# A change to a kernel

A Trainium2 kernel in raw Bass. Each change is traced through the code before it is run; then its result is given, and at the end why.

## The inputs

From the reference program:

~~~python
kernel_name = 'mk_cond_seq_d4_seqx_r8_1eba85'
~~~

The reference program's inputs, by name, type and shape:

~~~text
x: float32 [4, 256, 144]
cond_1152: float32 [4, 144]
L0_cond_W_qkv: float32 [144, 432]
L0_cond_b_qkv: float32 [432]
L0_cond_W_proj: float32 [144, 144]
L0_cond_b_proj: float32 [144]
L0_cond_W_fc1: float32 [144, 576]
L0_cond_b_fc1: float32 [576]
L0_cond_W_fc2: float32 [576, 144]
L0_cond_b_fc2: float32 [144]
L0_cond_W_ada: float32 [144, 864]
L0_cond_b_ada: float32 [864]
L1_cond_w_adaln: float32 [144, 864]
L1_cond_b_adaln: float32 [864]
L1_cond_w_qkv: float32 [144, 432]
L1_cond_b_qkv: float32 [432]
L1_cond_w_proj: float32 [144, 144]
L1_cond_b_proj: float32 [144]
L1_cond_w_gate: float32 [144, 4]
L1_cond_w1: float32 [4, 144, 576]
L1_cond_b1: float32 [4, 576]
L1_cond_w2: float32 [4, 576, 144]
L1_cond_b2: float32 [4, 144]
L2_cond_w_mod: float32 [144, 864]
L2_cond_b_mod: float32 [864]
L2_cond_w_qkv: float32 [144, 432]
L2_cond_b_qkv: float32 [432]
L2_cond_g_q: float32 [9]
L2_cond_g_k: float32 [9]
L2_cond_w_proj: float32 [144, 144]
L2_cond_b_proj: float32 [144]
L2_cond_w1: float32 [144, 576]
L2_cond_b1: float32 [576]
L2_cond_w2: float32 [576, 144]
L2_cond_b2: float32 [144]
L3_cond_P: float32 [144, 64]
L3_cond_W: float32 [2016, 144]
L3_cond_b: float32 [2016]
~~~

## The kernel

This version passes the check below. Parts that the changes do not touch are left out, as marked.

~~~python
import concourse.bass as bass
from concourse import mybir
from contextlib import ExitStack
def cond_sequence_kernel(nc, t, out):
    F32 = mybir.dt.float32
    BF16 = mybir.dt.bfloat16
    U32 = mybir.dt.uint32
    ALU = mybir.AluOpType
    ACT = mybir.ActivationFunctionType
    AX = mybir.AxisListType
    B, T, C = 4, 256, 144
    P = 128
    NT = T // P
    CR = C - P
    H, HD = 16, 9
    FF = 4 * C
    FC = FF // P
    FR = FF - FC * P
    NL, NU = 3, 12
    NE = 4
    EXPERTS = [1, NE, 1]
    EPS = 1e-6
    SCALE = float(HD) ** -0.5
    DR = 64
    NSK = DR * (DR - 1) // 2
    SLOTS = 6
    STACKS = 2 * SLOTS
    KS_ROWS = SLOTS * HD
    CH = [96, 96, 72]
    NCH = [2 * C // c for c in CH]
    QKJ = [[(0, 2), (2, 3)], [(0, 2), (2, 3)], [(0, 2), (2, 4)]]
    TAYLOR = 10
    SQUARINGS = 16
    def hidden_chunks(L):
        E = EXPERTS[L]
        groups = []
        for e in range(E):
            groups += [[(e, c, P) for c in range(FC)], [(e, FC, FR)]]
        return groups
    def experts_before(u):
        return sum(EXPERTS[k // B] for k in range(u))
    HG = H // 4
    ND, NA = 3, 2
    SCORES_AT = [(), (0, 1, 2), (3, 4, 5), (6, 7, 8), (9, 10, 11), (12, 13), (14, 15), ()]
    SPREAD_AT = 2
    VALUES_AT = {2: 0, 4: 1, 6: 2}
    DIVIDE_AT = {3: 0, 5: 1, 7: 2}
    def qk_jobs(u):
        return [("qk", u, 0), ("qk", u, 1)]
    def v_jobs(u):
        return [("v", u)] + ([("var", u)] if u // B == 2 else [])
    def spread_jobs(u):
        return [("rs", u, 0), ("rs", u, 1)] if u // B == 2 else []
    def mlp_at(u, g):
        E = EXPERTS[u // B]
        return range(g - 2, g - 1) if 0 <= g - 2 < E else (), range(g - 3, g - 2) if 0 <= g - 3 < E else ()
    def mlp_end(u):
        return 2 + EXPERTS[(u - 1) // B] if u >= 1 else 0
    def norm_at(u):
        return (4, 6) if mlp_end(u) < 4 else (7, 7)
    V_JOBS = [("wt", k) for k in range(8)] + [("vv", k) for k in range(4)] + [("pt",)]
    EXP_JOBS = ([("ut",), ("fro",)] + [("tay", k) for k in range(TAYLOR - 1)] + [("ft",)]
                + [("sq", k) for k in range(SQUARINGS)])
    T_JOBS = ([("vqt",), ("vvt",)] + [(s, k) for k in range(5) for s in ("nn", "tn")] + [("kk",), ("uu",)])
    U_JOBS = [[("gm", 0), ("gm", 1)], [("m", 0), ("m", 1)], [("m", 2), ("m", 3)]]
    def rotation_jobs(u, g):
        if u == 0:
            return V_JOBS[2 * g:2 * g + 1], V_JOBS[2 * g + 1:2 * g + 2]
        if u < B:
            return [], []
        if u == B:
            return [], [("qr", g)]
        if u < 2 * B:
            at = 8 + 16 * (u - B - 1) + 2 * g
            return [("qr", at)], [("qr", at + 1)]
        at = 8 * (u - 2 * B) + g
        basis = T_JOBS[at - 8:at - 7] if at >= 8 else []
        if at < 8:
            basis = [("qr", 56 + at)]
        if at < len(EXP_JOBS):
            return [EXP_JOBS[at]], basis
        at -= len(EXP_JOBS)
        return [], U_JOBS[at] if at < len(U_JOBS) else []
    def y_jobs(b):
        return [("t4", b), ("y", b)]
    d_order = [("ada", 0)]
    for u in range(2):
        d_order += [("t1", u)] + qk_jobs(u) + v_jobs(u)
    d_order += [("ada", 1), ("ada", 2)] + [("gate", L, b) for L in range(NL) for b in range(B)]
    d_order += [("s", 0, h) for h in range(H)] + [("nm", 0), ("t1", 2)] + qk_jobs(2)
    for u in range(NU + 1):
        if u == NU:
            d_order += [job for b in range(B - 1) for job in y_jobs(b)]
        for g in range(H // 2):
            if g == 0 and u + 2 < NU:
                d_order += v_jobs(u + 2)
            for i in range(3):
                if u + 1 < NU:
                    d_order += [("s", u + 1, h) for h in SCORES_AT[g][i:i + 1]]
                if i == 0 and u >= 1:
                    d_order += [("fc2", u - 1, e) for e in mlp_at(u - 1, g)[1]]
                if i == 0 and u < NU:
                    d_order += rotation_jobs(u, g)[0]
            if g == SPREAD_AT and u + 2 < NU:
                d_order += spread_jobs(u + 2)
            if g == 1 and u >= 1:
                d_order += [("t3", u - 1)] + ([("gl", u - 1)] if (u - 1) // B == 1 else [])
            if u < NU:
                d_order += rotation_jobs(u, g)[1]
            if g == H // 2 - 1 and u + 1 < NU:
                d_order += [("nm", u + 1)]
            if u + 3 < NU and g == norm_at(u)[1]:
                d_order += [("t1", u + 3)]
        if u + 3 < NU:
            d_order += qk_jobs(u + 3)
        if u < NU:
            d_order += [("proj", u)]
    d_order += y_jobs(B - 1)
    LN_ORDER = [(1, 0), (1, 1), (1, 2)]
    for u in range(NU):
        LN_ORDER += ([(2, u - 1)] if u >= 1 else []) + ([(1, u + 3)] if u + 3 < NU else [])
    LN_ORDER += [(2, NU - 1)]
    CONSTS = 15 + SQUARINGS
    W_IN = [16 * (8 + (0, 0, 16)[L]) for L in range(NL)]
    M_IN = [16 * (6 * EXPERTS[L] + (0, 2, 0)[L]) for L in range(NL)]
    d_no = {name: n for n, name in enumerate(d_order)}
    a_order = []
    for u in range(NU + 1):
        for g in range(H // 2):
            if u < NU:
                a_order += [("e", u, g)]
            if u >= 1:
                a_order += [("g", u - 1, k) for e in mlp_at(u - 1, g)[0] for k in (2 * e, 2 * e + 1)]
    a_no = {name: n for n, name in enumerate(a_order)}
    ctx = ExitStack()
    with ctx:
        def sb(name, shape, dt=F32):
            return ctx.enter_context(nc.sbuf_tensor(name, shape, dt))
        def sem(name):
            return ctx.enter_context(nc.semaphore(name))
        x = sb("x", [P, B, NT, C])
        xh = sb("xh", [P, NT, C])
        stats = sb("stats", [P, NT, 6])
        mv = sb("mv", [P, NT, 2])
        ve = sb("ve", [P, NT])
        rstd = sb("rstd", [P, NT])
        mhalf = sb("mhalf", [P, 1])
        phalf = sb("phalf", [P, 1])
        hT = sb("hT", [P, T])
        hTr = sb("hTr", [CR + 1, T])
        h2T = sb("h2T", [P, T])
        h2Tr = sb("h2Tr", [CR + 1, T])
        oT = sb("oT", [P, HG, T])
        ob = sb("ob", [P, T])
        rden = sb("rden", [P, T // 32])
        qt = ob
        parts = sb("parts", [96, 3, 4, T], BF16)
        r1 = sb("r1", [96, 4, T])
        qn = r1[0:72]
        qve = sb("qve", [P, T])
        qrs = sb("qrs", [P, T])
        pick = sb("pick", [72, 32])
        spread = sb("spread", [P, 4, 8, HD])
        QS = [sb(f"QS{i}", [KS_ROWS + 1, H, T], BF16) for i in range(2)]
        KS = [sb(f"KS{i}", [KS_ROWS + 1, H, T], BF16) for i in range(2)]
        V = [sb(f"V{i}", [P, NT, H, HD + 1]) for i in range(3)]
        nm = [sb(f"nm{i}", [P, NT, H], BF16) for i in range(2)]
        nmT = sb("nmT", [H, T], BF16)
        NPT = 4
        PT = sb("PT", [P, NPT, 4, T])
        G = sb("G", [P, 2, FC + 1, T])
        tmp = sb("tmp", [P, NT, C])
        acc = sb("acc", [P, NT, C])
        lraw = sb("lraw", [P, NT, NE])
        lg = sb("lg", [P, NT, NE])
        lgm = sb("lgm", [P, NT])
        lge = sb("lge", [P, NT, NE])
        cmpt = sb("cmpt", [P, NT, NE, NE])
        rank = sb("rank", [P, NT, NE])
        cwt = sb("cwt", [P, NT, NE])
        den = sb("den", [P, NT])
        cw = sb("cw", [P, NT, NE])
        cT = sb("cT", [P, B])
        cTr = sb("cTr", [CR, B])
        sT = sb("sT", [P, B])
        sTr = sb("sTr", [CR + 1, B])
        ee = sb("ee", [P, B])
        eer = sb("eer", [CR, B])
        sTb = PT[:, 0, 0:2, :].rearrange("p k t -> p (k t)").rearrange("p (b q) -> p b q", b=B)
        sTrb = PT[0:CR + 1, 1, 0:2, :].rearrange("p k t -> p (k t)").rearrange("p (b q) -> p b q", b=B)
        mod = sb("mod", [P, NL, 6, B])
        modr = sb("modr", [CR, NL, 6, B])
        gates = sb("gates", [P, NL, B, 2, C])
        ident = sb("ident", [P, P])
        identb = sb("identb", [P, P], BF16)
        Wada = sb("Wada", [P, NL, 6 * C])
        Wadar = sb("Wadar", [CR + 1, NL, 6 * C])
        Wqkv = sb("Wqkv", [P, NL, 3 * C])
        Wqkvr = sb("Wqkvr", [CR + 1, NL, 3 * C])
        gm = sb("gm", [P, 2 * H])
        gmr = sb("gmr", [CR + 1, 2 * H])
        Wp = sb("Wp", [P, NL, HG, C])
        W1 = [sb(f"W1_{L}", [P, EXPERTS[L], FF]) for L in range(NL)]
        W1r = [sb(f"W1r_{L}", [CR + 1, EXPERTS[L], FF]) for L in range(NL)]
        W2 = [sb(f"W2_{L}", [P, EXPERTS[L], FC + 1, C]) for L in range(NL)]
        Wg = sb("Wg", [P, NE])
        Wgr = sb("Wgr", [CR, NE])
        gq = sb("gq", [72, 2])
        old = Wada[:, :, :].rearrange("p l n -> p (l n)")
        qsq = old[0:72, 0:4 * T].rearrange("p (k t) -> p k t", t=T)
        old_at = [4 * T]
        def reuse(rows, *shape):
            n = 1
            for k in shape:
                n *= k
            part = old[0:rows, old_at[0]:old_at[0] + n]
            old_at[0] += n
            assert old_at[0] <= NL * 6 * C
            return part if len(shape) == 1 else part.rearrange("p (b n) -> p b n", b=shape[0])
        Wl = W1[1][0:126, :, :].rearrange("p e f -> p (e f)").rearrange("p (t c) -> p t c", t=16)
        WT = W2[1][:, :, :, :].rearrange("p e c n -> p (e c n)")[:, 0:NSK]
# ... lines 222 to 231 left out
        X = sb("X", [DR, B, DR])
        E0 = sb("E0", [DR, B, DR])
        Asq = E0
        Z = sb("Z", [DR, 2 * B, DR])
# ... lines 236 to 254 left out
        M = Wqkv[:, :, :].rearrange("p l n -> p (l n)")[:, 0:B * C].rearrange("p (b c) -> p b c", b=B)
        Mr = Wqkvr[0:CR, :, :].rearrange("p l n -> p (l n)")[:, 0:B * C].rearrange("p (b c) -> p b c", b=B)
        xT, xTr = hT, hTr[0:CR]
        scr = nc.dram_tensor("parts_scratch", (2, 3, 2 * C, T), BF16).ap()
        nmscr = nc.dram_tensor("maxima_scratch", (2, H, T), BF16).ap()
        vscr = nc.dram_tensor("skew_scratch", (B, NSK), F32).ap()
        A_ring = [ctx.enter_context(nc.psum_tensor(f"A{i}", [P, 4, T], F32)) for i in range(NA)]
        D_ring = [ctx.enter_context(nc.psum_tensor(f"D{i}", [P, 512], F32)) for i in range(ND)]
        O = ctx.enter_context(nc.psum_tensor("O", [P, T], F32))
# ... lines 264 to 319 left out
        def slot(name):
            if name in a_no:
                return a_no[name] % NA, a_no[name] // NA, a_full, a_free
            return d_no[name] % ND, d_no[name] // ND, d_full, d_free
        def D(name):
            return D_ring[d_no[name] % ND]
        def A(name):
            return A_ring[a_no[name] % NA]
        def written(eng, name):
            i, turn, full, _ = slot(name)
            eng.wait_ge(full[i], turn + 1)
        def used(eng, name):
            i, turn, _, free = slot(name)
            eng.wait_ge(free[i], turn + 1)
        def release(ins, name):
            i, _, _, free = slot(name)
            return ins.then_inc(free[i], 1)
        def hidden_jobs(u):
            return [("g", u, k) for k in range(len(hidden_chunks(u // B)))]
        def fc2_job(n):
            for u in range(NU):
                if n < EXPERTS[u // B]:
                    return ("fc2", u, n)
                n -= EXPERTS[u // B]
        def remainder(eng, u, j):
            if u // B == 2:
                eng.wait_ge(r1_done, 2 * (u - 2 * B) + j + 1)
            else:
                used(eng, ("qk", u, j))
        def norm_job(n):
            kind, u = LN_ORDER[n]
            return ("t1" if kind == 1 else "t3", u)
# ... lines 352 to 362 left out
            def load(into, dst, src):
                sp.dma_start(dst, src).then_inc(into, 16)
# ... lines 365 to 378 left out
            def load_mlp(L):
                if L == 1:
                    load(m_in[L], Wg[:, :], t["w_gate"][0:P, :])
                    load(m_in[L], Wgr[:, :], t["w_gate"][P:C, :])
                for e in range(EXPERTS[L]):
                    load(m_in[L], W1[L][:, e, :], t["w1"][L][e][0:P, :])
                    load(m_in[L], W1r[L][0:CR, e, :], t["w1"][L][e][P:C, :])
                    load(m_in[L], W1r[L][CR:CR + 1, e, :], t["b1"][L][e].unsqueeze(0))
                    load(m_in[L], W2[L][:, e, 0:FC, :], t["w2"][L][e][0:FC * P, :].rearrange("(c p) n -> p c n", p=P))
                    load(m_in[L], W2[L][0:FR, e, FC, :], t["w2"][L][e][FC * P:FF, :])
                    load(m_in[L], W2[L][FR:FR + 1, e, FC, :], t["b2"][L][e].unsqueeze(0))
# ... lines 390 to 395 left out
            def store_parts(u):
                L, i = u // B, u % 2
                sp.wait_ge(p1_done, 2 * u + 2)
                sp.wait_ge(p2_done, 2 * u + 2)
                sp.wait_ge(p3_done, 2 * u + 2)
                if u >= 2:
                    sp.wait_ge(stk_in[i], 16 * STACKS * (u // 2))
                for p in range(3):
                    sp.dma_start(scr[i, p].rearrange("(k r) t -> r k t", r=CH[L]),
                                 parts[0:CH[L], p, 0:NCH[L], :]).then_inc(parts_out[i], 16)
            def stack_parts(u):
                i = u % 2
                sp.wait_ge(parts_out[i], 16 * 3 * (u // 2 + 1))
                if u >= 2:
                    written(sp, ("e", u - 2, H // 2 - 1))
                for s, dst in enumerate((QS[i], KS[i])):
                    src = scr[i, :, s * C:(s + 1) * C, :].rearrange("p (h r) t -> p r h t", r=HD)
                    for slot in range(SLOTS):
                        part = ((0, 0, 0, 1, 1, 2), (0, 1, 2, 0, 1, 0))[s][slot]
                        sp.dma_start(dst[HD * slot:HD * slot + HD, :, :], src[part]).then_inc(stk_in[i], 16)
            def store_maxima(u):
                used(sp, ("nm", u))
                sp.dma_start(nmscr[u % 2], nmT[:, :]).then_inc(nm_out[u % 2], 16)
            def load_maxima(u):
                i = u % 2
                if u >= 2:
                    written(sp, ("e", u - 2, H // 2 - 1))
                sp.wait_ge(nm_out[i], 16 * (u // 2 + 1))
                sp.dma_start(QS[i][KS_ROWS:KS_ROWS + 1, :, :], nmscr[i].unsqueeze(0)).then_inc(nm_in[i], 16)
# ... lines 425 to 434 left out
            def skew_row(r):
                first = r * (2 * DR - 1 - r) // 2
                sp.dma_start(Up[r:r + 1, :, r + 1:DR], vscr[:, first:first + DR - 1 - r].unsqueeze(0),
                             allow_slow_non_contiguous=True).then_inc(up_in, 16)
# ... lines 439 to 463 left out
        def _(pool):
            count = [0]
            def link(ins):
                count[0] += 1
                ins.then_inc(pchain, 1)
                pool.wait_ge(pchain, count[0])
# ... lines 470 to 497 left out
            def deviation(n):
                pool.wait_ge(var_done, n + 1)
                if n >= 1:
                    pool.wait_ge(xh_ready, NT * n)
                nc.gpsimd.tensor_tensor(rstd[:, :], ve[:, :], mhalf[:, :].to_broadcast([P, NT]),
                                        ALU.pow).then_inc(rstd_done, 1)
            def third_parts(u):
                L = u // B
                for j, (a, b) in enumerate(QKJ[L]):
                    pool.wait_ge(p2_done, 2 * u + j + 1)
                    remainder(pool, u, j)
                    nc.gpsimd.tensor_tensor(parts[0:CH[L], 2, a:b, :], r1[0:CH[L], a:b, :],
                                            parts[0:CH[L], 1, a:b, :], ALU.subtract).then_inc(p3_done, 1)
            def residual(n):
                u, b = n // 2, (n // 2) % B
                if u // B == 1:
                    pool.wait_ge(mixed, b + 1)
                else:
                    used(pool, ("fc2", u, 0))
                nc.gpsimd.tensor_tensor(x[:, b, :, :], x[:, b, :, :], tmp[:, :, :], ALU.add).then_inc(x_new, 1)
            def rotation(name):
                if name[0] == "qr":
                    pool.wait_ge(sig_done, name[1] + 1)
                    if name[1] >= 1:
# ... lines 522 to 562 left out
        def _(act):
# ... lines 564 to 566 left out
            def modulate(u):
                L, b = u // B, u % B
                written(act, ("t1", u))
                if u >= 1:
                    written(act, ("v", u - 1))
                nc.scalar.activation(hT[:, :], D(("t1", u))[:, 0:T], ACT.Identity,
                                     scale=mod[:, L, 1, b:b + 1], bias=mod[:, L, 0, b:b + 1])
                release(nc.scalar.activation(hTr[0:CR, :], D(("t1", u))[0:CR, T:2 * T], ACT.Identity,
                                               scale=modr[:, L, 1, b:b + 1], bias=modr[:, L, 0, b:b + 1]),
                          ("t1", u))
# ... lines 577 to 596 left out
            def v_of(u):
                L = u // B
# ... lines 599 to 610 left out
            def first_parts(u):
                L, c = u // B, CH[u // B]
                act.wait_ge(parts_out[(u - 1) % 2], 16 * 3 * ((u - 1) // 2 + 1))
                for j, (lo, hi) in enumerate(QKJ[L]):
                    used(act, ("rs", u, j))
                    nc.scalar.copy(parts[0:c, 0, lo:hi, :], qn[:, lo:hi, :]).then_inc(p1_done, 1)
            def maxima(u):
                name = ("nm", u)
                written(act, name)
                if u >= 1:
                    act.wait_ge(nm_out[(u - 1) % 2], 16 * ((u - 1) // 2 + 1))
                release(nc.scalar.copy(nmT[:, :], D(name)[:, :].bitcast(BF16)[0:H, 0:T]), name)
            def hidden(u, e):
                L = u // B
                for k in (2 * e, 2 * e + 1):
                    group = hidden_chunks(L)[k]
                    name = ("g", u, k)
                    e0, c0, rows = group[0]
                    n = len(group)
                    at = experts_before(u) + e0
                    written(act, name)
                    if at == 0 and k == 0:
                        act.wait_ge(v_out, 16)
                    if at >= 2 and c0 == 0:
                        written(act, fc2_job(at - 2))
                    release(nc.scalar.activation(G[0:rows, at % 2, c0:c0 + n, :], A(name)[0:rows, 0:n, :],
                                                 ACT.Gelu_apprx_tanh), name)
            def modulate_mlp(u):
# ... lines 639 to 688 left out
        def _(dve):
            count = [0]
            def link(ins):
                count[0] += 1
                ins.then_inc(dchain, 1)
                dve.wait_ge(dchain, count[0])
# ... lines 695 to 709 left out
            def modulation(L):
                name = ("ada", L)
                written(dve, name)
                src = D(name)[:, 0:6 * B].rearrange("p (s b) -> p s b", b=B)
                srcr = D(name)[0:CR, 6 * B:12 * B].rearrange("p (s b) -> p s b", b=B)
                nc.vector.tensor_copy(mod[:, L, 0:4:3, :], src[:, 0:4:3, :])
                nc.vector.tensor_copy(modr[:, L, 0:4:3, :], srcr[:, 0:4:3, :])
                nc.vector.tensor_scalar(mod[:, L, 1:5:3, :], src[:, 1:5:3, :], 1.0, None, ALU.add)
                release(nc.vector.tensor_scalar(modr[:, L, 1:5:3, :], srcr[:, 1:5:3, :], 1.0, None, ALU.add),
                          name)
            def centre():
                dve.wait_ge(w_in[2], W_IN[2])
                for w, m in ((Wqkv, gm), (Wqkvr, gmr)):
                    wv = w[:, 2, 0:2 * C].rearrange("p (h r) -> p h r", r=HD)
                    link(nc.vector.tensor_reduce(m[:, :], wv, AX.X, ALU.add))
                    link(nc.vector.tensor_scalar(m[:, :], m[:, :], 1.0 / HD, None, ALU.mult))
                    nc.vector.tensor_tensor(wv, wv, m[:, :].unsqueeze(2).to_broadcast([w.shape[0], 2 * H, HD]),
                                            ALU.subtract).then_inc(centred, 1)
# ... lines 728 to 743 left out
            def ln_no(kind, u):
                return LN_ORDER.index((kind, u))
            def norm_1(u):
                if u < B:
                    dve.wait_ge(x_in, 16 * B)
                else:
                    dve.wait_ge(x_new, 2 * (u - B) + 2)
                layer_norm(ln_no(1, u), u % B)
            def variances(u):
                name = ("var", u)
                written(dve, name)
                if u > 2 * B:
                    dve.wait_ge(qrs_done, u - 2 * B)
                release(nc.vector.tensor_scalar(qve[:, :], D(name)[:, 0:T], EPS, None, ALU.add), name)
                dve.wait_ge(qsd_done, u - 2 * B + 1)
                link(nc.vector.reciprocal(qrs[:, :], qrs[:, :]))
                link(nc.vector.tensor_tensor(qt[:, :], qrs[:, :], qrs[:, :], ALU.mult))
                link(nc.vector.scalar_tensor_tensor(qt[:, :], qt[:, :], -0.5, qve[:, :], ALU.mult, ALU.mult))
                nc.vector.scalar_tensor_tensor(qrs[:, :], qt[:, :], 1.5, qrs[:, :], ALU.add,
                                               ALU.mult).then_inc(qrs_done, 1)
# ... lines 764 to 775 left out
                    if u >= 1:
                        dve.wait_ge(p3_done, 2 * u)
                    if L < 2:
                        name = ("qk", u, j)
                        ins = nc.vector.tensor_tensor(
                            r1[0:c, lo:hi, :], D(name)[0:c, 0:(hi - lo) * T].rearrange("p (k t) -> p k t", t=T),
                            parts[0:c, 0, lo:hi, :], ALU.subtract)
                        release(ins, name)
                    else:
                        used(dve, ("rs", u, j))
                        nc.vector.tensor_tensor(r1[0:c, lo:hi, :], qn[0:c, lo:hi, :], parts[0:c, 0, lo:hi, :],
                                                ALU.subtract).then_inc(r1_done, 1)
                    remainder(dve, u, j)
                    if u >= 1:
                        dve.wait_ge(parts_out[(u - 1) % 2], 16 * 3 * ((u - 1) // 2 + 1))
                    nc.vector.tensor_copy(parts[0:c, 1, lo:hi, :], r1[0:c, lo:hi, :]).then_inc(p2_done, 1)
            def maxima(u, h):
                name = ("s", u, h)
                written(dve, name)
                if u >= 2 and h == 0:
                    written(dve, ("nm", u - 2))
                release(nc.vector.tensor_reduce(nm[u % 2][:, :, h], D(name)[:, :].rearrange("p (n k) -> p n k", n=NT),
                                                  AX.X, ALU.max, negate=True), name)
            def residual(u):
                name = ("proj", u)
                written(dve, name)
                b = u % B
                release(gated(2 * u, D(name)[:, 0:NT * C].rearrange("p (n c) -> p n c", n=NT),
                              gates[:, u // B, b, 0, :]), name)
                used(dve, name)
                nc.vector.tensor_tensor(x[:, b, :, :], x[:, b, :, :], tmp[:, :, :], ALU.add).then_inc(x_new, 1)
            def gated(n, src, gate):
                if n >= 1:
                    dve.wait_ge(x_new, n)
                return nc.vector.tensor_tensor(tmp[:, :, :], src,
                                               gate.unsqueeze(1).to_broadcast([P, NT, C]), ALU.mult)
            def divide(u, q):
                n = HG * u + q
                dve.wait_ge(pv_step, n + 1)
                nc.vector.transpose(ob[:, :], O[:, :]).then_inc(o_read, 1)
                dve.wait_ge(o_read, n + 1)
                blocks = ob[:, :].rearrange("p (k r) -> p k r", r=32)
                link(nc.vector.reciprocal(rden[:, :], blocks[:, :, HD]))
                link(nc.vector.tensor_tensor(blocks, blocks, rden[:, :].unsqueeze(2).to_broadcast([P, T // 32, 32]),
                                             ALU.mult))
                if u >= 1:
                    written(dve, ("proj", u - 1))
                nc.vector.transpose(oT[:, q, :], ob[:, :]).then_inc(oT_done, 1)
                dve.wait_ge(oT_done, n + 1)
            WTv = WT[:, :].rearrange("c (p t) -> c t p", t=16)
            WTrv = WTr[0:CR, :].rearrange("c (p t) -> c t p", t=16)
            idb = ident[0:DR, 0:DR].unsqueeze(1).to_broadcast([DR, B, DR])
            def skew_vectors(name):
                written(dve, name)
                if name[0] == "wt":
                    q = name[1] // 2
                    dst, rows = ((WTv, P), (WTrv, CR))[name[1] % 2]
                    ins = nc.vector.tensor_copy(dst[:, 4 * q:4 * q + 4, :],
                                                D(name)[0:rows, 0:504].rearrange("c (t p) -> c t p", t=4))
                elif name[0] == "vv":
                    q = name[1]
                    ins = nc.vector.tensor_copy(vs[:, 504 * q:504 * q + 504], D(name)[0:B, 0:504])
                else:
                    ins = nc.vector.tensor_copy(Pt[:, :], D(name)[0:DR, 0:C])
                release(ins, name)
            def update_rows(j):
                norm, sa, g, sg, dot, w = (qsc[:, k:k + 1] for k in range(1, 7))
                alpha, head = vb[:, j:j + 1], heads[:, j:j + 1]
                dve.wait_ge(norm_done, j + 1)
                dve.wait_ge(dot_done, 2 * j + 2)
                link(nc.vector.scalar_tensor_tensor(sa, sg, 1.0, norm, ALU.subtract, ALU.mult))
                link(nc.vector.tensor_tensor(head, alpha, sa, ALU.add))
                link(nc.vector.tensor_scalar(g, sa, head, 1e-37, ALU.mult, ALU.max))
                nc.vector.reciprocal(g, g).then_inc(dchain, 1)
                nc.vector.tensor_scalar(w, Pt[:, j:j + 1], sa, dot, ALU.mult, ALU.add).then_inc(dchain, 1)
                count[0] += 2
                dve.wait_ge(dchain, count[0])
                link(nc.vector.scalar_tensor_tensor(w, w, g, below[:, j:j + 1], ALU.mult, ALU.mult))
                nc.vector.scalar_tensor_tensor(Pt[:, j + 1:C], vb[:, j + 1:C], w, Pt[:, j + 1:C], ALU.mult,
                                               ALU.add).then_inc(qr_done, 1)
            def exponential(name):
                kind = name[0]
                d = D(name)[0:DR, :]
                if kind == "ut":
                    written(dve, name)
                    release(nc.vector.tensor_tensor(Ask[:, :, :], Up[:, :, :],
                                                    d[:, 0:256].rearrange("p (b j) -> p b j", b=B), ALU.subtract),
                            name)
                    used(dve, name)
                    link(nc.vector.tensor_tensor(Asq[:, :, :], Ask[:, :, :], Ask[:, :, :], ALU.mult))
                    nc.vector.tensor_reduce(fr[:, :], Asq[:, :, :], AX.X, ALU.add).then_inc(fr_done, 1)
                elif kind == "fro":
                    written(dve, name)
                    release(nc.vector.tensor_copy(frb[:, :], d[:, 0:B]), name)
                    used(dve, name)
                    link(nc.vector.tensor_tensor(need[:, :, :],
                                                 frb[:, :].unsqueeze(2).to_broadcast([DR, B, SQUARINGS]),
                                                 thr[:, :].unsqueeze(1).to_broadcast([DR, B, SQUARINGS]), ALU.is_gt))
                    for s in range(2):
                        link(nc.vector.tensor_copy(needu[:, :, s, :], need[:, :, :].rearrange("p b k -> p k b")))
                    link(nc.vector.tensor_scalar(fac[:, :, :], need[:, :, :], -0.5, 1.0, ALU.mult, ALU.add))
                    n = SQUARINGS // 2
                    while n >= 1:
                        link(nc.vector.tensor_tensor(fac[:, :, 0:n], fac[:, :, 0:n], fac[:, :, n:2 * n], ALU.mult))
                        n //= 2
                    nc.vector.tensor_tensor(X[:, :, :], Ask[:, :, :], fac[:, :, 0:1].to_broadcast([DR, B, DR]),
                                            ALU.mult).then_inc(X_done, 1)
                    dve.wait_ge(X_done, 1)
                    nc.vector.scalar_tensor_tensor(E0[:, :, :], X[:, :, :], 1.0 / TAYLOR, idb, ALU.mult,
                                                   ALU.add).then_inc(E_done, 1)
                elif kind == "tay":
                    k = name[1]
                    dst = Z[:, 0:B, :] if k == TAYLOR - 2 else E0[:, :, :]
                    written(dve, name)
                    release(nc.vector.scalar_tensor_tensor(
                        dst, d[:, 0:B * DR].rearrange("p (b j) -> p b j", b=B), -1.0 / (TAYLOR - 1 - k), idb,
                        ALU.mult, ALU.add), name)
                elif kind == "ft":
                    written(dve, name)
                    release(nc.vector.tensor_copy(Z[:, B:2 * B, :], d[:, 0:B * DR].rearrange("p (b j) -> p b j", b=B)),
                            name)
                elif kind == "sq":
                    k = name[1]
                    written(dve, name)
                    release(nc.vector.copy_predicated(
                        Z[:, :, :],
                        needu[:, k, :, :].rearrange("p s b -> p (s b)").unsqueeze(2).to_broadcast([DR, 2 * B, DR]),
                        d.rearrange("p (b j) -> p b j", j=DR)), name)
                    if k == SQUARINGS - 1:
                        used(dve, name)
                        nc.vector.tensor_tensor(FmI[:, :, :], Z[:, B:2 * B, :], idb, ALU.subtract).then_inc(F_done, 1)
            def orthonormal(name):
                kind = name[0]
                d = D(name)
                if kind == "vqt":
                    written(dve, name)
                    nc.vector.tensor_copy(VqT[:, :], d[:, 0:DR])
                    release(nc.vector.tensor_copy(VqTr[:, :], d[0:CR, DR:2 * DR]), name)
                elif kind == "vvt":
                    written(dve, name)
                    nc.vector.tensor_copy(Nn[:, 0, :], d[0:DR, 0:DR])
                    release(nc.vector.tensor_copy(Nn[:, 1, :], d[0:DR, 0:DR]), name)
                    dve.wait_ge(tri_done, 2)
                    nc.vector.tensor_tensor(Tn[:, :], ident[0:DR, 0:DR], Nn[:, 0, :], ALU.subtract).then_inc(N_done, 1)
                elif kind == "nn":
                    written(dve, name)
                    dve.wait_ge(N_done, 1)
                    release(nc.vector.tensor_copy(Nn[:, :, :], d[0:DR, 0:2 * DR].rearrange("p (s j) -> p s j", s=2)),
                            name)
                elif kind == "tn":
                    written(dve, name)
                    release(nc.vector.tensor_tensor(Tn[:, :], Tn[:, :], d[0:DR, 0:DR], ALU.add), name)
                elif kind == "kk":
                    written(dve, name)
                    release(nc.vector.tensor_copy(Kq[:, :], d[0:DR, 0:C]), name)
                elif kind == "uu":
                    written(dve, name)
                    nc.vector.tensor_scalar(Ut[:, DR:C], d[0:DR, DR:C], -1.0, None, ALU.mult)
                    release(nc.vector.tensor_tensor(Ut[:, 0:DR], ident[0:DR, 0:DR], d[0:DR, 0:DR], ALU.subtract), name)
                elif kind == "gm":
                    k = name[1]
                    written(dve, name)
                    release(nc.vector.tensor_copy(Gm[:, 2 * k:2 * k + 2, :],
                                                  d[0:DR, 0:2 * C].rearrange("p (b c) -> p b c", b=2)), name)
                elif kind == "m":
                    b = name[1]
                    written(dve, name)
                    nc.vector.tensor_copy(M[:, b, :], d[:, 0:C])
                    release(nc.vector.tensor_copy(Mr[:, b, :], d[0:CR, C:2 * C]), name)
            def reflectors():
                dve.wait_ge(v_cut, 1)
                link(nc.vector.tensor_tensor(Vq[:, 0:DR], Vq[:, 0:DR], heads[:, :], ALU.add))
                link(nc.vector.tensor_tensor_reduce(out=junk2[:, :], in0=Vq[:, :], in1=Vq[:, :], scale=0.5,
                                                    scalar=1e-37, op0=ALU.mult, op1=ALU.add,
                                                    accum_out=qsc[:, 3:4]))
                nc.vector.tensor_copy(qsc[:, 7:8], qsc[:, 3:4]).then_inc(vn_done, 1)
                dve.wait_ge(vg_done, 1)
                nc.vector.tensor_scalar(Vq[:, :], Vq[:, :], qsc[:, 6:7], None, ALU.mult).then_inc(qr_done, 1)
            def rotate(b):
                name = ("t4", b)
                written(dve, name)
                if b >= 1:
                    written(dve, ("y", b - 1))
                nc.vector.tensor_copy(xT[:, :], D(name)[:, 0:T])
                release(nc.vector.tensor_copy(xTr[:, :], D(name)[0:CR, T:2 * T]), name)
                name = ("y", b)
                written(dve, name)
                release(nc.vector.tensor_tensor(x[:, b, :, :], D(name)[:, 0:NT * C].rearrange("p (n c) -> p n c", n=NT),
                                                x[:, b, :, :], ALU.add), name)
            def rotation(name):
                kind = name[0]
                if kind == "qr":
                    j = name[1]
                    written(dve, name)
                    release(nc.vector.tensor_copy(vb[:, j:C], D(name)[0:DR, j:C]), name)
                    used(dve, name)
                    nc.vector.tensor_tensor_reduce(out=junk[:, j:C], in0=vb[:, j:C], in1=vb[:, j:C], scale=1.0,
                                                   scalar=0.0, op0=ALU.mult, op1=ALU.add,
                                                   accum_out=qsc[:, 0:1]).then_inc(sig_done, 1)
                    nc.vector.tensor_scalar(qsc[:, 4:5], vb[:, j:j + 1], 0.0, 2.0, ALU.is_ge,
                                            ALU.mult).then_inc(dot_done, 1)
                    nc.vector.tensor_tensor_reduce(out=junk2[:, j:C], in0=Pt[:, j:C], in1=vb[:, j:C], scale=1.0,
                                                   scalar=0.0, op0=ALU.mult, op1=ALU.add,
                                                   accum_out=qsc[:, 5:6]).then_inc(dot_done, 1)
                elif name in EXP_JOBS:
                    exponential(name)
                else:
                    orthonormal(name)
            def mlp_gates(u):
                L, b = u // B, u % B
                name = ("gl", u)
                written(dve, name)
                if b >= 1:
                    dve.wait_ge(lge_done, b)
                gl = D(name)[:, 0:NT * NE].rearrange("p (n e) -> p n e", n=NT)
                release(nc.vector.tensor_copy(lraw[:, :, :], gl), name)
                used(dve, name)
                link(nc.vector.tensor_reduce(lgm[:, :], lraw[:, :, :], AX.X, ALU.max))
                nc.vector.tensor_tensor(lg[:, :, :], lraw[:, :, :],
                                        lgm[:, :].unsqueeze(2).to_broadcast([P, NT, NE]),
                                        ALU.subtract).then_inc(lgm_done, 1)
                dve.wait_ge(lgm_done, b + 1)
                link(nc.vector.memset(cmpt[:, :, :, :], 0.0))
                n_cmp = 0
                for f in range(NE):
                    for lo, hi, op in ((0, f, ALU.is_gt), (f + 1, NE, ALU.is_ge)):
                        if hi > lo:
                            nc.vector.tensor_tensor(
                                cmpt[:, :, lo:hi, f], lraw[:, :, f:f + 1].to_broadcast([P, NT, hi - lo]),
                                lraw[:, :, lo:hi], op).then_inc(dchain, 1)
                            n_cmp += 1
                count[0] += n_cmp
                dve.wait_ge(dchain, count[0])
                link(nc.vector.tensor_reduce(rank[:, :, :], cmpt[:, :, :, :], AX.X, ALU.add))
                dve.wait_ge(lge_done, b + 1)
                link(nc.vector.scalar_tensor_tensor(cwt[:, :, :], rank[:, :, :], 1.5, lge[:, :, :],
                                                    ALU.is_lt, ALU.mult))
                link(nc.vector.tensor_reduce(den[:, :], cwt[:, :, :], AX.X, ALU.add))
                link(nc.vector.reciprocal(den[:, :], den[:, :]))
                link(nc.vector.tensor_tensor(cw[:, :, :], cwt[:, :, :],
                                             den[:, :].unsqueeze(2).to_broadcast([P, NT, NE]), ALU.mult))
            def mixture(u, e):
                L, b = u // B, u % B
                name = ("fc2", u, e)
                written(dve, name)
                if L == 1:
                    for k in range(NT):
                        src = D(name)[:, k * C:(k + 1) * C]
                        if e == 0:
                            ins = nc.vector.tensor_scalar(acc[:, k, :], src, cw[:, k, e:e + 1], None, ALU.mult)
                        else:
                            ins = nc.vector.scalar_tensor_tensor(acc[:, k, :], src, cw[:, k, e:e + 1],
                                                                 acc[:, k, :], ALU.mult, ALU.add)
                    release(ins, name)
                    used(dve, name)
                    if e == NE - 1:
                        gated(2 * u + 1, acc[:, :, :], gates[:, L, b, 1, :]).then_inc(mixed, 1)
                else:
                    release(gated(2 * u + 1, D(name)[:, 0:NT * C].rearrange("p (n c) -> p n c", n=NT),
                                  gates[:, L, b, 1, :]), name)
            modulation(0)
            for u in range(2):
                norm_1(u)
                second_parts(u)
            for L in (1, 2):
                modulation(L)
            for L in range(NL):
                for b in range(B):
                    name = ("gate", L, b)
                    written(dve, name)
                    release(nc.vector.tensor_copy(gates[:, L, b, :, :],
                                                    D(name)[:, 0:2 * C].rearrange("p (s c) -> p s c", s=2)),
                              name)
            for h in range(H):
                maxima(0, h)
            norm_1(2)
            second_parts(2)
            row = None
            for u in range(NU + 1):
                if u == NU:
                    for b in range(B - 1):
                        rotate(b)
                if u >= 1:
                    dve.wait_ge(x_new, 2 * u - 1)
                    layer_norm(ln_no(2, u - 1), (u - 1) % B)
                if 2 * B <= u + 2 < NU:
                    variances(u + 2)
                for g in range(H // 2):
                    for i in range(3):
                        if u + 1 < NU:
                            for h in SCORES_AT[g][i:i + 1]:
                                maxima(u + 1, h)
                        if row is not None:
                            update_rows(row)
                            if row == DR - 1:
                                reflectors()
                            row = None
                        if i == 0 and u < NU:
                            for name in rotation_jobs(u, g)[0]:
                                if name in V_JOBS:
                                    skew_vectors(name)
                                else:
                                    rotation(name)
                                if name[0] == "qr":
                                    row = name[1]
                        if i == 1 and u >= 1:
                            for e in mlp_at(u - 1, g)[1]:
                                mixture(u - 1, e)
                    if row is not None:
                        update_rows(row)
                        row = None
                    if g == SPREAD_AT and 2 * B <= u + 2 < NU:
                        second_parts(u + 2)
                    if g == 1 and u >= 1 and (u - 1) // B == 1:
                        mlp_gates(u - 1)
                    if g in DIVIDE_AT and u < NU:
                        divide(u, DIVIDE_AT[g])
                    if u < NU:
                        for name in rotation_jobs(u, g)[1]:
                            if name in V_JOBS:
                                skew_vectors(name)
                            else:
                                rotation(name)
                            if name[0] == "qr":
                                row = name[1]
                    if u + 3 < NU and g == norm_at(u)[0]:
                        norm_1(u + 3)
                if u < NU:
                    divide(u, HG - 1)
                if u + 3 == 2 * B:
                    centre()
                if u + 3 < 2 * B:
                    second_parts(u + 3)
                if u < NU:
                    residual(u)
            dve.wait_ge(x_new, 2 * NU)
            rotate(B - 1)
        @block.tensor
        def _(pe):
            mm = nc.tensor.matmul
            issued = {"d": 0, "a": 0}
            def d_take(name):
                n = d_no[name]
                assert n == issued["d"], (name, n, issued["d"], d_order[issued["d"]])
                issued["d"] += 1
                if n >= ND:
                    pe.wait_ge(d_free[n % ND], n // ND)
                return D_ring[n % ND]
            def d_give(ins, name):
                return ins.then_inc(d_full[d_no[name] % ND], 1)
            def a_take(name):
                n = a_no[name]
                assert n == issued["a"]
                issued["a"] += 1
                if n >= NA:
                    pe.wait_ge(a_free[n % NA], n // NA)
                return A_ring[n % NA]
            def a_give(ins, name):
                return ins.then_inc(a_full[a_no[name] % NA], 1)
            pe.wait_ge(consts, CONSTS)
            pe.wait_ge(ada_in, 16 * 9)
            pe.wait_ge(silu_done, 2)
            def modulation(L):
                name = ("ada", L)
                d = d_take(name)
                for s in (0, 1, 3, 4):
                    for lo, rows, col in ((0, P, 0), (P, CR, 6 * B)):
                        o = d[0:rows, col + s * B:col + (s + 1) * B]
                        mm(o, Wada[:, L, s * C + lo:s * C + lo + rows], sT[:, :], start=True, stop=False)
                        last = mm(o, Wadar[:, L, s * C + lo:s * C + lo + rows], sTr[:, :], start=False, stop=True)
                d_give(last, name)
            def gate_rows(L, b):
                name = ("gate", L, b)
                d = d_take(name)
                for k, s in enumerate((2, 5)):
                    o = d[:, k * C:(k + 1) * C]
                    mm(o, sTb[:, b, :], Wada[:, L, s * C:(s + 1) * C], start=True, stop=False)
                    last = mm(o, sTrb[:, b, :], Wadar[:, L, s * C:(s + 1) * C], start=False, stop=True)
                d_give(last, name)
            def transposed(name, src, ready, value):
                d = d_take(name)
                pe.wait_ge(ready, value)
                for k in range(NT):
                    nc.tensor.transpose(d[:, k * P:(k + 1) * P], src[:, k, 0:P], ident[:, :])
                    last = nc.tensor.transpose(d[0:CR, T + k * P:T + (k + 1) * P], src[:, k, P:C], ident[:, :])
                d_give(last, name)
            def input_transposed(u):
                transposed(("t1", u), xh, xh_ready, NT * (LN_ORDER.index((1, u)) + 1))
            def qk_of(u):
                L = u // B
                if u % B == 0:
                    pe.wait_ge(w_in[L], W_IN[L])
                if u == 2 * B:
                    pe.wait_ge(centred, 2)
                used(pe, ("t1", u))
                c = CH[L]
                for j, (lo, hi) in enumerate(QKJ[L]):
                    name = ("qk", u, j)
                    d = d_take(name)
                    for k in range(lo, hi):
                        o = d[0:c, (k - lo) * T:(k - lo + 1) * T]
                        mm(o, Wqkv[:, L, k * c:(k + 1) * c], hT[:, :], start=True, stop=False)
                        last = mm(o, Wqkvr[:, L, k * c:(k + 1) * c], hTr[:, :], start=False, stop=True)
                    d_give(last, name)
            def v_of(u):
                L = u // B
                name = ("v", u)
                d = d_take(name)
                for k in range(NT):
                    o = d[:, k * C:(k + 1) * C]
                    mm(o, hT[:, k * P:(k + 1) * P], Wqkv[:, L, 2 * C:3 * C], start=True, stop=False)
                    last = mm(o, hTr[:, k * P:(k + 1) * P], Wqkvr[:, L, 2 * C:3 * C], start=False, stop=True)
                d_give(last, name)
                if L == 2:
                    name = ("var", u)
                    d = d_take(name)
                    for k in range(4):
                        pe.wait_ge(sq_done, 2 * (u - 2 * B) + k // 2 + 1)
                        last = mm(d[32 * k:32 * k + 32, 0:T], pick[:, :], qsq[:, k, :], start=True, stop=True)
                    d_give(last, name)
            def deviations(u):
                for j, (lo, hi) in enumerate(QKJ[u // B]):
                    name = ("rs", u, j)
                    d = d_take(name)
                    pe.wait_ge(qrs_done, u - 2 * B + 1)
                    for k in range(lo, hi):
                        last = mm(d[0:CH[2], (k - lo) * T:(k - lo + 1) * T],
                                  spread[:, k, :, :].rearrange("p k r -> p (k r)"), qrs[:, :],
                                  start=True, stop=True)
                    d_give(last, name)
            def scores(u, h):
                i = u % 2
                if h == 0:
                    pe.wait_ge(stk_in[i], 16 * STACKS * (u // 2 + 1))
                name = ("s", u, h)
                d = d_take(name)
                for k in range(NT):
                    last = mm(d[:, k * T:(k + 1) * T], QS[i][0:KS_ROWS, h, k * P:(k + 1) * P],
                              KS[i][0:KS_ROWS, h, :], start=True, stop=True)
                d_give(last, name)
            def maxima(u):
                name = ("nm", u)
                d = d_take(name)
                used(pe, ("s", u, H - 1))
                db = d[:, :].bitcast(BF16)
                for k in range(NT):
                    last = nc.tensor.transpose(db[0:H, k * P:(k + 1) * P], nm[u % 2][:, k, :], identb[:, :])
                d_give(last, name)
            def weights(u, g):
                i = u % 2
                if g == 0:
                    pe.wait_ge(nm_in[i], 16 * (u // 2 + 1))
                name = ("e", u, g)
                a = a_take(name)
                for hh in range(2):
                    for k in range(NT):
                        last = mm(a[:, 2 * hh + k, :], KS[i][:, 2 * g + hh, k * P:(k + 1) * P],
                                  QS[i][:, 2 * g + hh, :], start=True, stop=True)
                a_give(last, name)
            def values(u, q):
                n = HG * u + q
                used(pe, ("e", u, 2 * q + 1))
                if q == 0:
                    used(pe, ("v", u))
                if n >= 1:
                    pe.wait_ge(o_read, n)
                for k in range(NT):
                    for j in range(4):
                        last = mm(O[32 * j:32 * j + HD + 1, :], V[u % 3][:, k, 4 * q + j, :],
                                  PT[:, (2 * n + j // 2) % NPT, 2 * (j % 2) + k, :], start=k == 0, stop=k == NT - 1)
                last.then_inc(pv_step, 1)
# ... lines 1247 to 1268 left out
            def rotation(name):
                kind = name[0]
                if name in V_JOBS:
                    skew_vectors(name)
                    return
                if kind == "qr":
                    if name[1] == 0:
                        used(pe, ("pt",))
# ... lines 1277 to 1316 left out
                dd = d[0:DR, :]
                if kind == "qr":
                    j = name[1]
                    last = mm(dd[:, j:C], ident[0:DR, j:j + 1].to_broadcast([DR, DR]), Pt[:, j:C],
# ... lines 1321 to 1359 left out
            def rotate(b):
                transposed(("t4", b), x[:, b, :, :], x_new, 2 * (NU - B + b) + 2)
                name = ("y", b)
                d = d_take(name)
                used(pe, ("t4", b))
                used(pe, ("m", b))
                for k in range(NT):
                    o = d[:, k * C:(k + 1) * C]
                    mm(o, xT[:, k * P:(k + 1) * P], M[:, b, :], start=True, stop=False)
                    last = mm(o, xTr[:, k * P:(k + 1) * P], Mr[:, b, :], start=False, stop=True)
                d_give(last, name)
            def mlp_input(u):
                L = u // B
# ... lines 1373 to 1383 left out
            def fc1(u, e, part):
                L = u // B
# ... lines 1386 to 1400 left out
            def fc2(u, e, k):
                L = u // B
                at = experts_before(u) + e
                name = ("fc2", u, e)
                if k == 0:
# ... lines 1406 to 1408 left out
                for c in range(FC + 1):
                    rows = P if c < FC else FR + 1
                    last = mm(o, G[0:rows, at % 2, c, k * P:(k + 1) * P], W2[L][0:rows, e, c, :],
                              start=c == 0, stop=c == FC)
                if k == NT - 1:
                    d_give(last, name)
            def projection(u):
                name = ("proj", u)
                d = d_take(name)
                pe.wait_ge(oT_done, HG * (u + 1))
                for k in range(NT):
                    for q in range(HG):
                        last = mm(d[:, k * C:(k + 1) * C], oT[:, q, k * P:(k + 1) * P], Wp[:, u // B, q, :],
                                  start=q == 0, stop=q == HG - 1)
                d_give(last, name)
# ... lines 1424 to 1496 left out
def kernel(**inputs):
# ... lines 1498 to 1503 left out
    for name, value in inputs.items():
        a = _np.ascontiguousarray(value)
        arrays[f"in_{name}_dram"] = a
        aps[name] = nc.dram_tensor(f"in_{name}_dram", a.shape, _mybir.dt.from_np(a.dtype), kind="ExternalInput").ap()
    out = nc.dram_tensor("out_0_dram", (4, 256, 144), _mybir.dt.float32, kind="ExternalOutput").ap()
# ... lines 1509 to 1512 left out
~~~

## The check

Each version is built for the chip and then run in the instruction-level simulator with its race detector on. The run must end, and the outputs must be finite and agree with the reference within bounds. A version can fail by a data race, a semaphore race, a deadlock, NaN or inf, wrong values, a read of memory that it has not written, or a refusal by the build. The simulator fills memory that was never written with NaN and refuses most reads of bytes that still belong to an earlier tile.

## Change 1, to the kernel above

~~~diff
--- before.py
+++ after.py
@@ -63,24 +63,28 @@
                 + [("sq", k) for k in range(SQUARINGS)])
     T_JOBS = ([("vqt",), ("vvt",)] + [(s, k) for k in range(5) for s in ("nn", "tn")] + [("kk",), ("uu",)])
     U_JOBS = [[("gm", 0), ("gm", 1)], [("m", 0), ("m", 1)], [("m", 2), ("m", 3)]]
+    QR_AT = {}
+    at = 0
+    for u in range(1, 2 * B + 1):
+        for g in range(H // 2):
+            n = 2 if u > B and 2 <= g <= 6 else 1 if u > B or u == B and g >= 1 or g in (3, 6) else 0
+            n = min(n, DR - at)
+            if n:
+                QR_AT[u, g] = list(range(at, at + n))[::-1]
+            at += n
+    assert at == DR
     def rotation_jobs(u, g):
         if u == 0:
             return V_JOBS[2 * g:2 * g + 1], V_JOBS[2 * g + 1:2 * g + 2]
-        if u < B:
-            return [], []
-        if u == B:
-            return [], [("qr", g)]
+        steps = [("qr", j) for j in QR_AT.get((u, g), ())]
         if u < 2 * B:
-            at = 8 + 16 * (u - B - 1) + 2 * g
-            return [("qr", at)], [("qr", at + 1)]
+            return steps[1:], steps[:1]
         at = 8 * (u - 2 * B) + g
         basis = T_JOBS[at - 8:at - 7] if at >= 8 else []
-        if at < 8:
-            basis = [("qr", 56 + at)]
-        if at < len(EXP_JOBS):
-            return [EXP_JOBS[at]], basis
-        at -= len(EXP_JOBS)
-        return [], U_JOBS[at] if at < len(U_JOBS) else []
+        if at >= len(EXP_JOBS):
+            at -= len(EXP_JOBS)
+            return [], U_JOBS[at] if at < len(U_JOBS) else []
+        return [EXP_JOBS[at]] + steps[1:], basis + steps[:1]
     def y_jobs(b):
         return [("t4", b), ("y", b)]
     d_order = [("ada", 0)]
~~~

### Trace

1. The diff, hunk by hunk. There is one hunk, all of it Python that decides job placement.
   - Added table `QR_AT`: for u = 1..8 and g = 0..7 it lists the "qr" steps, in descending order.
   - `rotation_jobs` for u < 2B: the empty return for u < B and the fixed placement for u == B and u = 5..7 give way to `steps[1:], steps[:1]`.
   - `rotation_jobs` for u >= 2B: the `basis = [("qr", 56 + at)]` branch is gone. The return is now `[EXP_JOBS[at]] + steps[1:], basis + steps[:1]`.
   - Touched through these: `d_order`, `d_no`, the slot of each D job (3 PSUM tensors of the D ring, `d_full`, `d_free`), and the position of qr work on PE and DVE (Pool and ACT loops are partly unprinted). No shape or buffer is altered.

2. Does the table place all 64 steps?
   - For u = 1, 2, 3 only g in (3, 6) count, two each, giving steps 0..5.
   - For u = 4, g = 1..7 give 7 steps, 6..12.
   - For u = 5, g = 0, 1, 7 give one each and g = 2..6 give two each, 13 in all: steps 13..25. u = 6 gives 26..38 and u = 7 gives 39..51.
   - For u = 8: g=0 has 52, g=1 has 53, g=2 has 54 and 55, g=3 has 56 and 57, g=4 has 58 and 59, g=5 has 60 and 61, g=6 has 62 and 63. At g=7 `min(n, DR - at)` is 0.
   
   `assert at == DR` holds with 64.

3. Does the reversal put the steps in the wrong order? For two steps the list is `[at+1, at]`, so `steps[1:]` is `[at]` and goes in the first half, while `steps[:1]` is `[at+1]` and goes in the second half. For one step, `steps[1:]` is empty and the step falls in the second half. The sequence 0..63 is therefore ascending in `d_order` and in the DVE loop.

4. Is each qr step followed by its `update_rows` before the next one on DVE?
   - A step in the second half sets `row`, and the next g at i = 0 runs `update_rows(row)` before the first-half jobs. Across u the variable `row` is kept.
   - A step in the first half is set at i = 0 and updated at i = 1, before the second half.
   - Step 63 sits in the second half of u=8, g=6. Its update and `reflectors()` run at g=7, i=0, before `("vqt",)` at u=9, g=0.
   
   For `update_rows` that closes in the right order.

5. Are the inputs of step 0 ready at u=1, g=3? `V_JOBS` has 13 entries, with `("pt",)` at index 12, placed at u=0, g=6. PE has `used(pe, ("pt",))` at step 0. The aliases of the work buffers in the left-out lines 222 to 254 and the Pool and ACT bodies are not printed, so no claim is made on them.

6. The new first half at u = 8 can hold two jobs. At g = 2..6 it is an EXP job plus a qr step:
   - g=2: `("tay", 0)` and qr 54;
   - g=3: `("tay", 1)` and qr 56;
   - g=4: `("tay", 2)` and qr 58;
   - g=5: `("tay", 3)` and qr 60;
   - g=6: `("tay", 4)` and qr 62.
   
   Before the change every first half held at most one job. The data dependence alone is fine: DVE performs the previous `update_rows`, then the tay job, then the qr step, and PE takes the tay job before the qr step.

7. Do three D slots still suffice when DVE consumes out of `d_order`? `d_order` for one g writes, at i = 0: the score, then `("fc2", u - 1, e)`, then `rotation_jobs(u, g)[0]`; then the score of i = 1. DVE consumes in another order. At i = 0 it takes the score, the pending update and the first-half rotation jobs. At i = 1 it runs `maxima(u + 1, h)` first, then the pending update, and only then `mixture(u - 1, e)`, under `if i == 1 and u >= 1`. So fc2 stays held past the maxima of i = 1.

8. Which fc2 jobs fall at u = 8? `mlp_at(7, g)` has E = EXPERTS[1] = 4, and its second range is nonempty for 0 <= g-3 < 4, that is g = 3..6. The g = 2 trip has no fc2, so it closes. The first collision is at g = 3, with e = 0.

9. The trip u = 8, g = 3 by hand. `SCORES_AT[3]` is (6, 7, 8). Give fc2 the number n:
   - s(9,6): n-1
   - fc2(7,0): n, slot n%3
   - tay 1: n+1
   - qr 56: n+2
   - s(9,7): n+3, slot n%3 again.
   
   PE at s(9,7): `d_take` asserts the job is next in `d_order`, then runs `pe.wait_ge(d_free[n % ND], n // ND)` with number n+3. That needs n//3 + 1 releases of this slot, and the last of those is the release of fc2(7,0).

10. Who releases fc2(7,0)? In `mixture` with L = 1 the line is `release(ins, name)` on the second k, on DVE. Pool does not release it: for u // B == 1 its `residual` waits on `mixed`. So the only release is in the DVE stream after `maxima(9, 7)`.

11. What does DVE do before it? After qr 56, at i = 1, `maxima(9, 7)` begins with `written(dve, ("s", 9, 7))`, a wait for `d_full` of slot n%3 to reach (n+3)//3 + 1. The fc2 matmuls bring it only to n//3 + 1. Still missing is `d_give` of s(9,7), whose matmuls PE has not issued because it stands at `d_take`. PE waits on DVE and DVE on PE.

12. Could another path free the slot, or could hidden PE code issue s(9,7) elsewhere? The assertion in `d_take` fixes PE's order of takes to `d_order` whatever the left-out loop looks like. PE cannot take s(9,7) before fc2(7,0), tay 1 and qr 56. The ring has `ND` = 3, and DVE instructions follow program order in its block. The Trainium skill's PSUM page calls the VectorE queue strict FIFO, so mixture cannot run ahead.

13. Was the old placement safe? At u = 8 the old first half held one EXP job: fc2 n, tay n+1, s(9,7) n+2, a different slot from fc2. The next score, s(9,8) at n+3, belongs to i = 2, after mixture. At u = 5..7 in the new version the first half still has one qr job, so s(i=1) is n+2 there too and those units pass. Only u = 8, g = 3 onwards closes the cycle.

14. Weighing. The table, the step order and the pt dependence hold on the printed lines. The Pool and ACT loops cannot be judged, but nothing printed shows a race there. The cycle in steps 9 to 11 does not depend on timing: at u = 8, g = 3, PE waits for the release of fc2(7,0) while DVE waits for s(9,7). The forecast is a hang partway through, before any output check.

Verdict before the run: it deadlocks (chance of passing: 4 in 100).

### Result

The version deadlocked.

~~~text
DeadlockException: Deadlock detected!
simulate(): machine quiescent with 41 timeline(s) still parked — deadlock:
  core 0 I-1474: parked on SemWait { wait: SyncWait { sync_type: semaphore, id: 106, ant_name: Some("a_full0"), wait_mode: sem_ge_imm, wait_value: Some(52), wait_reg: None }, receive_overhead_ns: 4 }
  core 0 I-4152: parked on SemWait { wait: SyncWait { sync_type: semaphore, id: 100, ant_name: Some("d_full0"), wait_mode: sem_ge_imm, wait_value: Some(114), wait_reg: None }, receive_overhead_ns: 7 }
  core 0 I-475: parked on SemWait { wait: SyncWait { sync_type: semaphore, id: 105, ant_name: Some("d_free2"), wait_mode: sem_ge_imm, wait_value: Some(121), wait_reg: None }, receive_overhead_ns: 0 }
  core 0 I-7245: parked on SemWait { wait: SyncWait { sync_type: semaphore, id: 103, ant_name: Some("d_free0"), wait_mode: sem_ge_imm, wait_value: Some(113), wait_reg: None }, receive_overhead_ns: 29 }
[cut]
~~~

## Trying a fix

Steps 9 to 11 found this. `d_full0` at 114 and `d_free0` at 113 both fit one slot-0 job, number 339, which is s(9,7): DVE awaits its matmuls, PE its slot. The message is cut. Unit 8 must have no qr step in a first half.

~~~diff
--- before.py
+++ after.py
@@ -68,5 +68,5 @@
     for u in range(1, 2 * B + 1):
         for g in range(H // 2):
-            n = 2 if u > B and 2 <= g <= 6 else 1 if u > B or u == B and g >= 1 or g in (3, 6) else 0
+            n = 2 if B < u < 2 * B and 1 <= g <= 6 else 1 if u >= B or g in (3, 6) else 0
             n = min(n, DR - at)
             if n:
~~~

The counts become 6 for u = 1..3, 8 for u = 4, 14 for each of u = 5..7 and 8 for u = 8: 64 in all. Unit 8 regains its original placement, so s(9,7) is n+2 and misses the slot of fc2. Every position from u = 4 on was used by the passing kernel. The remaining risk is the early steps at u = 1..3, whose buffers and Pool or ACT order are partly unprinted. Chance of passing: 86 in 100.

The patched version passed the check.

The run confirms that 64 steps with unit 8 at its older placement finish without a fault; the patched version was not run on a chip. The patch cures the cycle and keeps the early steps at u = 1..3, but gives up the pairs at u = 8. "Unit 8 must have no qr step in a first half" is too wide: at g = 2 there is no fc2 job, so a qr step in that first half does not make the cycle. Another candidate, not tried, is to run `mixture` before the score of `i == 1`; whether it is safe rests on the left-out PE loop.

## Why change 1 failed

The rule comes from the code: PE takes jobs in `d_order` and waits for a slot's earlier release, so a job that VectorE releases only after the next score must lie fewer than `ND` places before that score. The older first half of unit 8 held one job, which kept the distance at 2. The waits are real semaphore waits, so a chip would hang too (not run).

The trace in hindsight. The forecast was right, and by the real cause. Step 9 decided it: its n is 336, counting `d_order` from the start. Steps 7 and 10 supply the late release.

Step 5 rightly left the unprinted aliases and loops alone; the patched version passes with the same early steps at u = 1..3, so the checker finds no failure there. The result also bears out step 13's view that one first-half job is safe: the patched version has one at u = 8, g = 3. The `d_free2` 121 wait fits job 362, `("nm", 9)`, a later job held up behind the cycle.

To carry over. When jobs are moved in an issue list over a PSUM ring, count the places in the list from the job that the consumer releases late to the job it waits for first (here 336 to 339, so 3); if that distance reaches the ring size, the two engines wait on each other.
